# A change to a kernel

A Trainium2 kernel in raw Bass. Each change is traced through the code before it is run; then its result is given, and at the end why.

## The inputs

From the reference program:

~~~python
kernel_name = 'mk_decoder_postln_d2_seqx_r4_6eb10c'
~~~

The reference program's inputs, by name, type and shape:

~~~text
x: float32 [8, 256, 256]
ctx_1024: float32 [8, 256, 256]
fside_BxSxS2_0: float32 [8, 256, 256]
mask_BxS2_bf1: bool [8, 256]
mask_BxSxS2_ik1: int32 [8, 256, 256]
L0_attn_W: float32 [768, 256]
L0_attn_b: float32 [768]
L0_xattn_Wq: float32 [256, 256]
L0_xattn_Wk: float32 [256, 256]
L0_xattn_Wv: float32 [256, 256]
L0_xattn_Wo: float32 [256, 256]
L0_xattn_bo: float32 [256]
L0_xattn_g1: float32 [256]
L0_xattn_b1: float32 [256]
L0_xattn_g2: float32 [256]
L0_xattn_b2: float32 [256]
L0_ffn_n1_w: float32 [256]
L0_ffn_n2_w: float32 [256]
L0_ffn_wq: float32 [256, 256]
L0_ffn_wk: float32 [256, 256]
L0_ffn_wv: float32 [256, 256]
L0_ffn_wo: float32 [256, 256]
L0_ffn_qn_w: float32 [16]
L0_ffn_kn_w: float32 [16]
L0_ffn_gate_w: float32 [4, 256]
L0_ffn_e0_up: float32 [512, 256]
L0_ffn_e0_down: float32 [256, 512]
L0_ffn_e1_w1: float32 [512, 256]
L0_ffn_e1_w2: float32 [512, 256]
L0_ffn_e1_down: float32 [256, 512]
L0_ffn_e2_l1: float32 [512, 256]
L0_ffn_e2_l2: float32 [512, 512]
L0_ffn_e2_l3: float32 [512, 512]
L0_ffn_e2_l4: float32 [256, 512]
L0_ffn_e3_down: float32 [256, 256]
L0_ffn_e3_up: float32 [512, 256]
L0_ffn_e3_out: float32 [256, 512]
L1_attn_ln_w: float32 [256]
L1_attn_ln_b: float32 [256]
L1_attn_Wq: float32 [256, 256]
L1_attn_bq: float32 [256]
L1_attn_Wk: float32 [256, 256]
L1_attn_bk: float32 [256]
L1_attn_Wv: float32 [256, 256]
L1_attn_bv: float32 [256]
L1_attn_Wo: float32 [256, 256]
L1_attn_bo: float32 [256]
L1_xattn_wq_k: float32 [256, 256]
L1_xattn_wq_b: float32 [256]
L1_xattn_wk_k: float32 [256, 256]
L1_xattn_wk_b: float32 [256]
L1_xattn_wv_k: float32 [256, 256]
L1_xattn_wv_b: float32 [256]
L1_xattn_wo_k: float32 [256, 256]
L1_xattn_wo_b: float32 [256]
L1_ffn_wg: float32 [256, 8]
L1_ffn_w1: float32 [8, 256, 1024]
L1_ffn_b1: float32 [8, 1024]
L1_ffn_w2: float32 [8, 1024, 256]
L1_ffn_b2: float32 [8, 256]
~~~

## The kernel

This version passes the check below. Parts that the changes do not touch are left out, as marked.

~~~python
from contextlib import ExitStack
import numpy as np
import concourse.bass as bass
from concourse import mybir
F32 = mybir.dt.float32
BF16 = mybir.dt.bfloat16
I32 = mybir.dt.int32
U32 = mybir.dt.uint32
U8 = mybir.dt.uint8
ALU = mybir.AluOpType
ACT = mybir.ActivationFunctionType
AX = mybir.AxisListType
P = 128
B, S, C = 8, 256, 256
H, D = 16, 16
CC = C // P
TT = S // P
PAIRS = H // 2
LAYERS = 5
STREAMS = 2
HID = 512
E1, DFF, CAP = 8, 1024, int(1.25 * B * S / 8)
KEEP = 192
SKIP = C - KEEP
Q_PARTS = (0, 0, 1, 1, 0, 2)
K_PARTS = (0, 1, 0, 1, 2, 0)
ROWS = 16 * len(Q_PARTS)
SHIFT = 3
LOW = -1.0e30
CAUSAL = (0, 2)
SELF_LN = (1, 2, 3)
class Signal:
    def __init__(self, name, sem, known, step=1):
        self.name, self.sem, self.known, self.step, self.count = name, sem, known, step, 0
    def __call__(self, *label):
        self.count += self.step
        assert self.known["pass"] or not label or (self.name, label) not in self.known, label
        self.known[self.name, label] = self.count
        return self.sem, self.step
    def at(self, *label):
        assert not self.known["pass"] or (self.name, label) in self.known, (self.name, label)
        return self.sem, self.known.get((self.name, label), self.step)
def build(nc, t, known):
    outer = ExitStack()
    with outer:
        x5_dram = nc.dram_tensor("x5_rows", [B * S, C], F32, kind="Internal").ap()
        slots_dram = nc.dram_tensor("slot_rows", [E1 * CAP, C], F32, kind="Internal").ap()
        expert_dram = nc.dram_tensor("expert_rows", [E1 * CAP, C], F32, kind="Internal").ap()
        with ExitStack() as ctx:
            attention_layers(nc, ctx, t, known, x5_dram)
        with ExitStack() as ctx:
            routed_mixture(nc, ctx, t, known, x5_dram, slots_dram, expert_dram)
PARTS, SHIFTED, EXP = PAIRS, PAIRS + 1, PAIRS + 2
def schedule():
    def between(s, l, at=0):
# ... lines 56 to 63 left out
        elif l == 3:
            steps = [["y"], ["y1"], ["yT"], ["w"], ["stat"], ["norm"], [], [], [], ["T", "k", "q"], ["split"]]
        else:
            steps = [["y"], ["y1"], ["yT"], ["w"], ["stat"], ["norm"], [], ["out"]]
        layer = {"T": n, "q": n, "k": n, "v": n, "again": n, "inverse": n, "spread": n, "split": n}
        named = {"y1": ("y", s, l, 1), "Tf": ("T", s, "f", 0)}
        return {at + i: [named.get(x, (x, s, layer.get(x, l), 0)) for x in xs] for i, xs in enumerate(steps)}
    def begin(s, at=0):
        return {at: [("context", s, 0, 0), ("T", s, 0, 0)], at + 1: [("q", s, 0, 0)],
                SHIFTED: [("k", s, 0, 0), ("split", s, 0, 0)]}
    def after_experts(s, at=0):
        steps = [[("stat", s, "f", 0)], [("norm", s, "f", 0)], []] + [[(x, s, 3, 0)] for x in
                                                                      ("T", "q", "k", "again", "split")]
        return {at + i: xs for i, xs in enumerate(steps)}
    def attend(s, l, other):
        for p in range(PAIRS):
            yield ("max", s, l, p)
            yield from other.get(p, ())
        yield ("parts", s, l, 0)
        yield from other.get(PARTS, ())
        yield ("shift", s, l, 0)
        yield ("v", s, l, 0)
        yield from other.get(SHIFTED, ())
        for p in range(PAIRS):
            yield ("exp", s, l, p)
            if p >= 2:
                yield ("mix", s, l, p - 2)
            yield from other.get(EXP + p, ())
        yield ("mix", s, l, PAIRS - 2)
        yield ("mix", s, l, PAIRS - 1)
    def experts(s, other, names):
        places = PLACES[len(names)]
        for n, (name, e) in enumerate(names):
            yield (name, s, 2, e)
            for k in places[n]:
                yield from other.get(k, ())
    FIRST = [("e2a", 0), ("e3b", 0), ("e2b", 0), ("down", 3), ("e2c", 0), ("e1a", 0), ("down", 2), ("e1b", 0),
             ("down", 1)]
    SECOND = [("e0", 0), ("e2a", 0), ("e3a", 0), ("down", 0), ("e2b", 0), ("e3b", 0), ("e2c", 0), ("down", 3),
              ("e1a", 0), ("down", 2), ("e1b", 0), ("down", 1)]
    PLACES = {9: [[0, 1], [2], [3], [4, 5], [6], [9], [], [], []],
# ... lines 105 to 110 left out
    for l in (1, 2):
        order += attend(0, l, between(1, l - 1))
        order += attend(1, l, between(0, l))
    kept = {k: [x for x in v if x[0] not in ("e0", "e3a", "down")] for k, v in between(1, 2, 0).items()}
    order += experts(0, kept, FIRST)
    order += experts(1, after_experts(0), SECOND)
# ... lines 117 to 123 left out
def attention_layers(nc, ctx, t, known, x5_dram):
    def sb(name, shape, dt=F32):
        return ctx.enter_context(nc.sbuf_tensor(name, shape, dt))
    work = []
    def signal(name, step=1):
        sem = ctx.enter_context(nc.semaphore(name))
        work.append(sem)
        return Signal(name, sem, known, step)
# ... lines 132 to 158 left out
    X = [sb(f"x{s}", [P, TT, C]) for s in range(STREAMS)]
    HB = [sb(f"h{s}", [P, TT, C]) for s in range(STREAMS)]
    HT = [sb(f"hT{s}", [P, CC, S]) for s in range(STREAMS)]
    T = [sb(f"t{s}", [P, TT, C]) for s in range(STREAMS)]
    QK = [sb(f"qk{s}", [P, 2, CC, S]) for s in range(STREAMS)]
    SP = sb("split", [P, 6, CC * S], BF16)
    QKS = [sb(f"stack{s}", [ROWS + SHIFT, H // 2, 2, 2, S], BF16) for s in range(STREAMS)]
    V = [sb(f"v{s}", [P, TT, H, 32]) for s in range(STREAMS)]
    GP = [sb(f"gp{s}", [P, TT, S]) for s in range(STREAMS)]
    NQ = [sb(f"nq{s}", [P, TT, S], BF16) for s in range(STREAMS)]
    NK = [sb(f"nk{s}", [P, TT, S], BF16) for s in range(STREAMS)]
    PR = sb("probs", [P, 5, 2, TT, S])
    HIDDEN = [PR[:, k, :, :, :].rearrange("p a b c -> p (a b) c") for k in range(5)]
# ... lines 172 to 175 left out
    ST = [sb(f"st{s}", [P, TT, 6]) for s in range(STREAMS)]
    MV = [sb(f"mv{s}", [P, TT, 2]) for s in range(STREAMS)]
    VE = [sb(f"ve{s}", [P, 2, TT]) for s in range(STREAMS)]
    RSTD = [sb(f"rstd{s}", [P, 2, TT]) for s in range(STREAMS)]
    MX = [sb(f"mx{s}", [P, H, TT]) for s in range(STREAMS)]
    MB = [sb(f"max_parts{s}", [P, TT, 2, SHIFT, H // 2], BF16) for s in range(STREAMS)]
    MT = [sb(f"mT{s}", [SHIFT * H, S], BF16) for s in range(STREAMS)]
    RS = [sb(f"rs{s}", [P, TT, H]) for s in range(STREAMS)]
    NR = [sb(f"nr{s}", [P, TT, 2 * H]) for s in range(STREAMS)]
    NT = [sb(f"nT{s}", [2 * H, S]) for s in range(STREAMS)]
    GT = [sb(f"gt{s}", [P, 10, TT, 4]) for s in range(STREAMS)]
    GM = [sb(f"gmx{s}", [P, 6, TT]) for s in range(STREAMS)]
    SLOT = [ctx.enter_context(nc.psum_tensor(f"slot{i}", [P, TT, S], F32)) for i in range(4)]
    BANK = [ctx.enter_context(nc.psum_tensor(f"bank{i}", [P, 2, S], F32)) for i in range(4)]
    bank_filled = signal("bank_filled")
# ... lines 191 to 193 left out
    dve_read = signal("dve_read")
    exped = signal("exped")
    maxed = signal("maxed")
    dve_step = signal("dve_step")
    act_step = signal("act_step")
    pool_step = signal("pool_step")
    dve_chain = signal("dve_chain")
    pool_chain = signal("pool_chain")
# ... lines 202 to 208 left out
    consts_in = ctx.enter_context(nc.semaphore("consts_in"))
    weights_in = [ctx.enter_context(nc.semaphore(f"weights_in{l}")) for l in range(LAYERS + 1)]
    arrived = ctx.enter_context(nc.semaphore("arrived"))
    rounds_ended = ctx.enter_context(nc.semaphore("rounds_ended"))
    released = ctx.enter_context(nc.semaphore("released"))
    COL = {n: i for i, n in enumerate(
        ["g1", "b1", "g2", "b2", "n1", "n2", "lw", "lb", "bqA", "bkA", "bqD", "bkD", "bqE", "bkE", "qn"])}
    GAIN = {1: ("g1", "b1"), 2: ("n1", None), 3: ("lw", "lb"), "f": ("n2", None)}
    QB = {0: "bqA", 3: "bqD", 4: "bqE"}
    KB = {0: "bkA", 3: "bkD", 4: "bkE"}
    def col(name, c=0):
        i = 2 * COL[name] + c
        return cols[:, i:i + 1]
    VROW = {0: 0, 3: 2, 4: 4}
    OROW = {1: 1, 3: 3, 4: 5}
# ... lines 224 to 230 left out
    CONSTS = [(ident, "ident"), (rope_swap, "rope_swap"), (head_sum, "head_sum"), (head_spread, "head_spread"), (rope_cos, "rope_cos"),
              (rope_sin, "rope_sin"), (cols, "cols"), (rows, "rows"), (gate, "gate"), (prefer, "prefer")]
    EXPERTS = [(up0, "up0"), (l1, "l1"), (l2, "l2"), (downs, "downs"), (down3, "down3"), (l3, "l3"), (up3, "up3"),
               (up1a, "up1a"), (up1b, "up1b")]
    with nc.Block() as block:
# ... lines 236 to 251 left out
        def _(pool):
            pool.memset(neg_half[:, :, :], -0.5)
            pool.memset(eps_col[:, :], eps_f)
            pool.memset(sum_cols[:, 0:D], 0.0)
            pool.memset(sum_cols[:, D:32], 1.0)
        @block.vector
        def _(dve):
            for s in range(STREAMS):
                dve.memset(QKS[s][ROWS:ROWS + SHIFT, :, 1, :, :], 1.0)
            dve.memset(ones_row[:, :], 1.0)
            dve.wait_ge(consts_in, 16 * (len(CONSTS) + 2))
            dve.tensor_copy(ident_b[:, :], ident[:, :])
            dve.tensor_copy(causal_q[:, :], X[0][:, 0, 0:P])
            dve.tensor_copy(causal_k[:, :], X[0][:, 1, 0:P])
            for name in ("bqA", "bqD", "bqE", "qn"):
                at = cols[:, 2 * COL[name]:2 * COL[name] + (1 if name == "qn" else 2)]
                dve.tensor_scalar(at, at, 0.25, None, ALU.mult)
    block = ctx.enter_context(nc.Block())
    ROUNDS = B // STREAMS
    SCHEDULE = schedule()
    def finish(eng, i):
        eng.drain()
        eng.sem_inc(arrived, 1)
        eng.wait_ge(released, i + 1)
    def bank_of(*label):
        return BANK[known.get(("bank", label), 0)]
    def slot_of(*label):
        return SLOT[known.get(("slot", label), 0)]
    def mixing(s, l, p):
        return mixed.at(s, l, p) if p % 2 == 0 else bank_filled.at("o", s, l, p // 2)
    READER = {"T": act_read, "TC": act_read, "q": act_read, "k": act_read, "neg": act_read, "sums": act_read, "inverse": act_read, "q2": dve_read, "k2": dve_read, "o": act_read,
              "y": dve_read, "yT": act_read, "w": dve_read, "gate": dve_read, "e0": act_read, "e1a": act_read,
              "e1b": dve_read, "e2a": act_read, "e2b": act_read, "e2c": act_read, "e3a": act_read, "e3b": act_read,
              "down": dve_read}
    def reader(label):
        kind, s, l = label[:3]
        if kind == "v":
            return dve_read if l in VROW else act_read
        return READER[kind]
    @block.tensor
    def _(pe):
# ... lines 293 to 295 left out
        def bank(*label):
            at = turns["bank"] % 4
            turns["bank"] += 1
            if last_in_bank[at] is not None:
                pe.wait_ge(*reader(last_in_bank[at]).at(*last_in_bank[at]))
            last_in_bank[at] = label
            known["bank", label] = at
            return BANK[at]
        def slot(phase, *label):
            k = turns["slot"] % len(SLOT)
            turns["slot"] += 1
            if last_in_slot[k] is not None:
                was, lab = last_in_slot[k]
                pe.wait_ge(*(maxed if was == "max" else exped).at(*lab))
            last_in_slot[k] = (phase, label)
            known["slot", (phase, *label)] = k
            return SLOT[k]
        def transposes(label, src):
            ps = bank(*label)
            for c in range(CC):
                for tt in range(TT):
                    mm = pe.transpose(ps[:, c, tt * P:(tt + 1) * P], src[:, tt, c * P:(c + 1) * P], ident[:, :])
            mm.then_inc(*bank_filled(*label))
        def turn(s, l):
            if l == 0:
                pe.wait_ge(*x_in[s].at())
                transposes(("T", s, l), X[s])
                return
            pe.wait_ge(*dve_step.at("h", s, l))
            transposes(("T", s, l), X[s] if l == 4 else HB[s])
        def turn_context(s):
            pe.wait_ge(*dve_step.at("hc", s))
            transposes(("TC", s, 0), HB[s])
        def source(s, l):
            if l == 1:
                pe.wait_ge(*act_read.at("TC", s, 0))
                return GP[s]
            if l == 4:
                pe.wait_ge(*ctx_in[s].at(4))
                return T[s]
            return HT[s]
        def project(kind, s, l, w, src):
            ps = bank(kind, s, l)
            for co in range(CC):
                for ci in range(CC):
                    mm = pe.matmul(ps[:, co, :], proj[:, w, ci, co * P:(co + 1) * P], src[:, ci, :],
                                   start=ci == 0, stop=ci == CC - 1)
            mm.then_inc(*bank_filled(kind, s, l))
        def project_rows(kind, s, l, w, src):
            ps = bank(kind, s, l)
            for tt in range(TT):
                for ci in range(CC):
                    mm = pe.matmul(ps[:, tt, :], src[:, ci, tt * P:(tt + 1) * P], proj[:, w, ci, :],
                                   start=ci == 0, stop=ci == CC - 1)
            mm.then_inc(*bank_filled(kind, s, l))
        def rotary_partners(s, l):
            for n, kind in enumerate(("q", "k")):
                pe.wait_ge(*act_read.at(kind, s, l))
                ps = bank(kind + "2", s, l)
                pe.matmul(ps[:, :, :], rope_swap[:, :], QK[s][:, n, :, :], start=True, stop=True)\
                    .then_inc(*bank_filled(kind + "2", s, l))
        def head_sums(s):
            ps = bank("sums", s, 2)
            pe.wait_ge(*act_step.at("sqk", s))
            for tt in range(TT):
                for n in range(2):
                    for c in range(CC):
                        at = (n * CC + c) * (H // CC)
                        mm = pe.matmul(ps[:, tt, at:at + H // CC], (HB, T)[n][s][:, c, tt * P:(tt + 1) * P],
                                       head_sum[:, :], start=True, stop=True)
            mm.then_inc(*bank_filled("sums", s, 2))
        def turn_inverses(s):
            ps = bank("inverse", s, 2)
            pe.wait_ge(*dve_step.at("inverse", s))
            for tt in range(TT):
                mm = pe.transpose(ps[0:2 * H, 0, tt * P:(tt + 1) * P], NR[s][:, tt, :], ident[:, :])
            mm.then_inc(*bank_filled("inverse", s, 2))
        def spread_inverses(s):
            pe.wait_ge(*act_read.at("inverse", s, 2))
            for n, kind in enumerate(("q", "k")):
                ps = bank(kind + "2", s, 2)
                for c in range(CC):
                    mm = pe.matmul(ps[:, c, :], head_spread[:, n * CC + c, :], NT[s][:, :], start=True, stop=True)
                mm.then_inc(*bank_filled(kind + "2", s, 2))
        def scores_for_max(s, l, p):
            if p == 0:
                pe.wait_ge(*stack_in[s].at(l, len(Q_PARTS) - 1))
                if l == 1:
                    pe.wait_ge(*pool_step.at("m_row", s))
            for h in (2 * p, 2 * p + 1):
                ps = slot("max", s, l, h)
                for qt in range(TT):
                    n = (qt + 1) * P if l in CAUSAL else S
                    masked = l in CAUSAL or l in (1, 4)
                    mm = pe.matmul(ps[:, qt, 0:n], queries(s, h)[0:ROWS, qt * P:(qt + 1) * P],
                                   keys(s, h)[0:ROWS, 0:n], start=True, stop=not masked)
                    if l in CAUSAL:
                        mm = pe.matmul(ps[:, qt, qt * P:n], ident_b[:, :], causal_q[:, :],
# ... lines 394 to 399 left out
        def turn_maxima(s, l):
            ps = bank("neg", s, l)
            out = ps[:, 0, :].bitcast(BF16)
            pe.wait_ge(*dve_step.at("parts", s, l))
            for qt in range(TT):
                mm = pe.transpose(out[0:SHIFT * H, qt * P:(qt + 1) * P],
                                  MB[s][:, qt, :, :, :].rearrange("p a b c -> p (a b c)"), ident_b[:, :])
            mm.then_inc(*bank_filled("neg", s, l))
        def scores_for_exp(s, l, p):
            if p == 0:
                pe.wait_ge(*shift_in[s].at(l, 1))
            for h in (2 * p, 2 * p + 1):
                ps = slot("exp", s, l, h)
                for kt in range(TT):
                    q0 = kt * P if l in CAUSAL else 0
                    masked = l in CAUSAL or l == 4
                    mm = pe.matmul(ps[:, kt, q0:S], keys(s, h)[:, kt * P:(kt + 1) * P],
                                   queries(s, h)[:, q0:S], start=True, stop=not masked)
                    if l in CAUSAL:
                        mm = pe.matmul(ps[:, kt, kt * P:(kt + 1) * P], ident_b[:, :], causal_k[:, :],
# ... lines 420 to 423 left out
        def mix_values(s, l, p):
# ... lines 425 to 429 left out
            if l == 4:
                pe.wait_ge(*dve_step.at("weighted", s, p))
                pe.wait_ge(*pool_step.at("weighted", s, p))
            k = p % 3
            for a in range(2):
# ... lines 435 to 437 left out
                if l == 4:
                    for kt in range(TT):
                        pe.matmul(out, sum_cols[:, :], PR[:, k, a, kt, :], start=kt == 0, stop=False)
                    for kt in range(TT):
                        mm = pe.matmul(out, V[s][:, kt, h, :], PR[:, 3 + p % 2, a, kt, :], start=False,
                                       stop=kt == TT - 1)
                else:
                    for kt in range(TT):
                        q0 = kt * P if l in CAUSAL else 0
                        mm = pe.matmul(out[:, q0:S], V[s][:, kt, h, :], PR[:, k, a, kt, q0:S],
                                       start=kt == 0, stop=kt == TT - 1)
            if p % 2 == 0:
                mm.then_inc(*mixed(s, l, p))
            else:
                mm.then_inc(*bank_filled("o", s, l, p // 2))
        def turn_outputs(s, l, qt):
            if qt == 0:
                pe.wait_ge(*act_read.at("o", s, l, PAIRS // 2 - 1))
            O = QK[s][:, :, :, :].rearrange("p a b c -> p (a b) c")
            ps = bank("y", s, l, qt)
            for g in range(4):
                mm = pe.transpose(ps[:, g // 2, (g % 2) * P:(g % 2 + 1) * P], O[:, g, qt * P:(qt + 1) * P],
                                  ident[:, :])
            mm.then_inc(*bank_filled("y", s, l, qt))
        def expert(kind, s, w, src, kc, halves=2):
            for half in range(halves):
                ps = bank(kind, s, 2, half)
                for j in range(2):
                    o = (2 * half + j) * P
                    for k in range(kc):
                        mm = pe.matmul(ps[:, j, :], w[:, k, o:o + P], src[:, k, :], start=k == 0, stop=k == kc - 1)
                mm.then_inc(*bank_filled(kind, s, 2, half))
        def expert_down(s, e, src):
            ps = bank("down", s, 2, e)
            for tt in range(TT):
                for k in range(4):
                    mm = pe.matmul(ps[:, tt, 0:KEEP], src[:, k, tt * P:(tt + 1) * P], downs[:, e, k, :],
                                   start=k == 0, stop=k == 3)
            mm.then_inc(*bank_filled("down", s, 2, e))
        with pe.Fori(0, ROUNDS) as i:
            for step, s, l, n in SCHEDULE:
# ... lines 479 to 488 left out
                elif step == "v":
                    project_rows("v", s, l, wv(l), source(s, l))
                elif step == "again" and l == 2:
                    head_sums(s)
                elif step == "inverse":
                    turn_inverses(s)
                elif step == "spread":
                    spread_inverses(s)
                elif step == "again" and l == 3:
                    rotary_partners(s, l)
                elif step == "max":
# ... lines 500 to 508 left out
                elif step == "yT":
                    pe.wait_ge(*dve_read.at("y", s, l, TT - 1))
                    transposes(("yT", s, l), HB[s])
                elif step == "w" and l > 0:
                    pe.wait_ge(*act_read.at("yT", s, l))
                    project_rows("w", s, l, wo(l), HT[s])
                elif step == "gate":
                    pe.wait_ge(weights_in[LAYERS], 16 * len(EXPERTS))
                    pe.wait_ge(*act_read.at("T", s, "f"))
                    ps = bank("gate", s, 2)
                    for tt in range(TT):
                        for ci in range(CC):
                            mm = pe.matmul(ps[:, tt, 0:4], HT[s][:, ci, tt * P:(tt + 1) * P], gate[:, ci, :],
                                           start=ci == 0, stop=ci == CC - 1)
                    mm.then_inc(*bank_filled("gate", s, 2))
# ... lines 524 to 549 left out
    def _(act):
        free = {k: None for k in range(5)}
        def take(k, reader_is_through):
            if free[k] is not None:
                act.wait_ge(*free[k])
            free[k] = reader_is_through
        def read_turned(kind, s, l, dst, names):
            act.wait_ge(*bank_filled.at(kind, s, l))
            ps = bank_of(kind, s, l)
            if names is None:
                act.activation(dst[:, :, :], ps[:, :, :], ACT.Copy).then_inc(*act_read(kind, s, l))
                return
            gain, bias = names
            for c in range(CC):
                a = act.activation(dst[:, c, :], ps[:, c, :], ACT.Identity, scale=col(gain, c),
                                   bias=col(bias, c) if bias else 0.0)
            a.then_inc(*act_read(kind, s, l))
        def read_projected(kind, s, l):
            n = "qk".index(kind)
            act.wait_ge(*bank_filled.at(kind, s, l))
            if l == 0:
                act.wait_ge(*pool_step.at("nk", s))
            ps = bank_of(kind, s, l)
            scale = 0.25 if kind == "q" and l != 2 else 1.0
            bias = (QB, KB)[n].get(l)
            part = SP[:, 3 * n, :].rearrange("p (c t) -> p c t", c=CC)
            if l == 2:
                act.wait_ge(*dve_step.at("x", s, l))
                act.activation((HB, T)[n][s][:, :, :], ps[:, :, :], ACT.Square).then_inc(*act_step("sq" + kind, s))
            if bias is None:
                if l == 2:
                    scale = col("qn", n)
                else:
                    act.activation(part, ps[:, :, :], ACT.Identity, scale=scale)
                a = act.activation(QK[s][:, n, :, :], ps[:, :, :], ACT.Identity, scale=scale)
            else:
                for c in range(CC):
                    if l != 3:
                        act.activation(part[:, c, :], ps[:, c, :], ACT.Identity, bias=col(bias, c), scale=scale)
                    a = act.activation(QK[s][:, n, c, :], ps[:, c, :], ACT.Identity, bias=col(bias, c), scale=scale)
            a.then_inc(*act_read(kind, s, l))
        def exponentials(s, l, p):
            take(p % 3, mixing(s, l, p))
            for a in range(2):
# ... lines 594 to 597 left out
                if l in CAUSAL or l == 1:
                    for kt in range(TT):
                        q0 = kt * P if l in CAUSAL else 0
                        e = act.activation(dst[:, kt, q0:S], ps[:, kt, q0:S], ACT.Exp,
                                           bias=m_col[s][:, kt:kt + 1] if l == 1 else 0.0)
                else:
                    e = act.activation(dst, ps[:, :, :], ACT.Exp)
                e.then_inc(*exped(s, l, h))
        def hidden(kind, s, k, func, through, halves=2):
            take(k, through)
            for half in range(halves):
                act.wait_ge(*bank_filled.at(kind, s, 2, half))
                act.activation(HIDDEN[k][:, 2 * half:2 * half + 2, :], bank_of(kind, s, 2, half)[:, :, :], func)\
                   .then_inc(*act_read(kind, s, 2, half))
        with act.Fori(0, ROUNDS) as i:
            for step, s, l, n in SCHEDULE:
                if step == "T":
                    read_turned("T", s, l, HT[s], GAIN.get(l))
                elif step == "context":
                    read_turned("TC", s, 0, GP[s], ("g2", "b2"))
                elif step in ("q", "k"):
                    read_projected(step, s, l)
                elif step == "v" and l not in VROW:
                    act.wait_ge(*bank_filled.at("v", s, l))
                    for tt in range(TT):
                        a = act.activation(V[s][:, tt, :, 0:D],
                                           bank_of("v", s, l)[:, tt, :].rearrange("p (h d) -> p h d", d=D), ACT.Copy)
                    a.then_inc(*act_read("v", s, l))
                elif step == "again" and l == 2:
                    act.wait_ge(*bank_filled.at("sums", s, l))
                    act.activation(NR[s][:, :, :], bank_of("sums", s, l)[:, :, 0:2 * H], ACT.Sqrt, bias=eps_col[:, :],
                                   scale=1.0 / D).then_inc(*act_read("sums", s, l))
                elif step == "inverse":
                    act.wait_ge(*bank_filled.at("inverse", s, l))
                    act.activation(NT[s][:, :], bank_of("inverse", s, l)[0:2 * H, 0, :], ACT.Copy)\
                       .then_inc(*act_read("inverse", s, l))
                elif step == "shift":
                    act.wait_ge(*bank_filled.at("neg", s, l))
# ... lines 636 to 639 left out
                elif step == "mix" and n % 2 == 1:
                    act.wait_ge(*bank_filled.at("o", s, l, n // 2))
                    O = QK[s][:, :, :, :].rearrange("p a b c -> p (a b) c")
# ... lines 643 to 645 left out
                elif step == "route":
                    act.wait_ge(*dve_step.at("gate_sub", s))
                    act.activation(GT[s][:, 1, :, :], GT[s][:, 0, :, :], ACT.Exp).then_inc(*act_step("gate_exp", s))
                elif step == "e0":
# ... lines 650 to 664 left out
    def _(dve):
        def then(ins):
            ins.then_inc(*dve_chain())
            dve.wait_ge(dve_chain.sem, dve_chain.count)
        def later(ins):
            ins.then_inc(*dve_chain())
            return dve_chain.count
        def read(count):
            dve.wait_ge(dve_chain.sem, count)
        def statistics(s, src, label, mean_square):
            for tt in range(TT):
                a = dve.bn_stats(ST[s][:, tt, :], src[:, tt, :])
            then(a)
            for tt in range(TT):
                a = dve.bn_aggr(MV[s][:, tt, :], ST[s][:, tt, :])
            if mean_square:
                then(a)
                then(dve.tensor_tensor(VE[s][:, 0, :], MV[s][:, :, 0], MV[s][:, :, 0], ALU.mult))
                a = dve.tensor_tensor(MV[s][:, :, 1], VE[s][:, 0, :], MV[s][:, :, 1], ALU.add)
            a.then_inc(*dve_step("stat", *label))
        def centred(s, src, dst, which):
            for tt in range(TT):
                a = dve.tensor_scalar(dst[:, tt, :], src[:, tt, :], MV[s][:, tt, 0:1], RSTD[s][:, which, tt:tt + 1],
                                      ALU.subtract, ALU.mult)
            return a
        def normalise(s, l, after):
            dve.wait_ge(*pool_step.at("rstd", s, l))
            if after in SELF_LN:
                centred(s, T[s], HB[s], 1).then_inc(*dve_step("h", s, after))
                centred(s, T[s], X[s], 0).then_inc(*dve_step("x", s, after))
            else:
                centred(s, T[s], X[s], 0).then_inc(*dve_step("h", s, after))
        def read_values(s, l):
            dve.wait_ge(*bank_filled.at("v", s, l))
            ps = bank_of("v", s, l)
            dve.wait_ge(*pool_step.at("v_zeros" if l == 4 else "v_ones", s))
            for tt in range(TT):
                a = dve.tensor_tensor(V[s][:, tt, :, 0:D], ps[:, tt, :].rearrange("p (h d) -> p h d", d=D),
                                      rows[:, VROW[l], :].rearrange("p (h d) -> p h d", d=D), ALU.add)
            a.then_inc(*dve_read("v", s, l))
        def partners(s, l):
            for n, kind in enumerate(("q", "k")):
                dve.wait_ge(*bank_filled.at(kind + "2", s, l))
                sin = rope_sin[:, :].unsqueeze(1).to_broadcast([P, CC, S])
                dve.tensor_tensor((HB, T)[n][s][:, :, :], bank_of(kind + "2", s, l)[:, :, :], sin, ALU.mult)\
                   .then_inc(*dve_read(kind + "2", s, l))
        def rotate(s, l):
            done = []
            for n, kind in enumerate(("q", "k")):
                dve.wait_ge(*dve_read.at(kind + "2", s, l))
                dve.wait_ge(*pool_step.at("cos" + kind, s, l))
                done.append(later(dve.tensor_tensor(QK[s][:, n, :, :], QK[s][:, n, :, :], (HB, T)[n][s][:, :, :],
                                                    ALU.add)))
            return done
        def normalise_heads(s, l):
            for n, kind in enumerate(("q", "k")):
                dve.wait_ge(*bank_filled.at(kind + "2", s, l))
                dve.wait_ge(*act_read.at(kind, s, l))
                dve.tensor_tensor(QK[s][:, n, :, :], QK[s][:, n, :, :], bank_of(kind + "2", s, l)[:, :, :], ALU.mult)\
                   .then_inc(*dve_read(kind + "2", s, l))
        def split(s, l):
            full = [QK[s][:, n, :, :].rearrange("p a b -> p (a b)") for n in range(2)]
            part = [[SP[:, 3 * n + j, :] for j in range(3)] for n in range(2)]
            whole = l in (2, 3)
            done = rotate(s, l) if l == 3 else None
            for n, kind in enumerate("qk"):
                if whole:
                    if l == 3:
                        read(done[n])
                    else:
                        dve.wait_ge(*dve_read.at(kind + "2", s, l))
                    then(dve.tensor_copy(part[n][0], full[n]))
                else:
                    dve.wait_ge(*act_read.at(kind, s, l))
                then(dve.tensor_tensor(full[n], full[n], part[n][0], ALU.subtract))
                then(dve.tensor_copy(part[n][1], full[n]))
                a = dve.tensor_tensor(part[n][2], full[n], part[n][1], ALU.subtract)
            a.then_inc(*dve_step("split", s, l))
        def maximum(s, l, p):
            for h in (2 * p, 2 * p + 1):
                dve.wait_ge(*slot_filled.at("max", s, l, h))
                ps = slot_of("max", s, l, h)
                if l in CAUSAL:
                    for qt in range(TT):
                        a = dve.tensor_reduce(MX[s][:, h, qt:qt + 1], ps[:, qt, 0:(qt + 1) * P], AX.X, ALU.max)
                else:
                    a = dve.tensor_reduce(MX[s][:, h, :], ps[:, :, :], AX.X, ALU.max)
                a.then_inc(*maxed(s, l, h))
        def maxima_parts(s, l):
            m = MX[s][:, :, :].rearrange("p (h a) q -> p q a h", a=2)
            dve.wait_ge(*maxed.at(s, l, H - 1))
            then(dve.tensor_scalar(MB[s][:, :, :, 0, :], m, -1.0, None, ALU.mult))
            then(dve.tensor_tensor(m, m, MB[s][:, :, :, 0, :], ALU.add))
            then(dve.tensor_scalar(MB[s][:, :, :, 1, :], m, -1.0, None, ALU.mult))
            then(dve.tensor_tensor(m, m, MB[s][:, :, :, 1, :], ALU.add))
            dve.tensor_scalar(MB[s][:, :, :, 2, :], m, -1.0, None, ALU.mult).then_inc(*dve_step("parts", s, l))
        def outputs(s, l, qt):
            dve.wait_ge(*bank_filled.at("y", s, l, qt))
            ps = bank_of("y", s, l, qt)[:, :, :].rearrange("p a (b e) -> p (a b) e", e=32)
            then(dve.reciprocal(RS[s][:, qt, :].unsqueeze(2), ps[:, :, D:D + 1]))
            dst = HB[s][:, qt, :].rearrange("p (h d) -> p h d", d=D)
            dve.tensor_tensor(dst, ps[:, :, 0:D], RS[s][:, qt, :].unsqueeze(2).to_broadcast([P, H, D]), ALU.mult)\
               .then_inc(*dve_read("y", s, l, qt))
        def residual(s, l):
            t_, x_ = T[s][:, :, :], X[s][:, :, :]
            if l == 0:
                dve.wait_ge(*dve_read.at("y", s, l, TT - 1))
                then(dve.tensor_tensor(t_, x_, HB[s][:, :, :], ALU.add))
                return
            dve.wait_ge(*bank_filled.at("w", s, l))
            ps = bank_of("w", s, l)
            if l == 2:
                dve.tensor_copy(T[s][:, :, 0:SKIP], X[s][:, :, 0:SKIP])
                dve.tensor_tensor(T[s][:, :, SKIP:C], ps[:, :, SKIP:C], X[s][:, :, SKIP:C], ALU.add)\
                   .then_inc(*dve_read("w", s, l))
            else:
                dve.wait_ge(*pool_step.at("xb", s, l))
                dve.tensor_tensor(t_, ps[:, :, :], x_, ALU.add).then_inc(*dve_read("w", s, l))
            dve.wait_ge(*dve_read.at("w", s, l))
        def routing(s):
            g = lambda k: GT[s][:, k, :, :]
            m = lambda k: GM[s][:, k, :]
            wide = lambda k: GM[s][:, k, :].unsqueeze(2).to_broadcast([P, TT, 4])
            dve.wait_ge(*dve_read.at("gate", s, 2))
            then(dve.tensor_tensor(g(3), g(2), wide(0), ALU.is_equal))
            then(dve.tensor_tensor(g(3), g(3), prefer[:, :, :], ALU.mult))
            then(dve.tensor_reduce(m(1), g(3), AX.X, ALU.max))
            then(dve.tensor_tensor(g(4), prefer[:, :, :], wide(1), ALU.is_equal))
# ... lines 793 to 809 left out
        def read_gate(s):
            dve.wait_ge(*bank_filled.at("gate", s, 2))
            dve.tensor_scalar(GT[s][:, 2, :, :], bank_of("gate", s, 2)[:, :, 0:4], 3.4028235e38, -3.4028235e38,
                              ALU.min, ALU.max).then_inc(*dve_read("gate", s, 2))
            dve.wait_ge(*dve_read.at("gate", s, 2))
            then(dve.tensor_reduce(GM[s][:, 0, :], GT[s][:, 2, :, :], AX.X, ALU.max))
            dve.tensor_tensor(GT[s][:, 0, :, :], GT[s][:, 2, :, :],
                              GM[s][:, 0, :].unsqueeze(2).to_broadcast([P, TT, 4]), ALU.subtract)\
               .then_inc(*dve_step("gate_sub", s))
        def add_expert(s, e):
            dve.wait_ge(*bank_filled.at("down", s, 2, e))
            ps = bank_of("down", s, 2, e)
            for tt in range(TT):
                acc = T[s][:, tt, SKIP:C]
                a = dve.scalar_tensor_tensor(out=acc, in0=ps[:, tt, 0:KEEP], scalar=GT[s][:, 9, tt, e:e + 1], in1=acc,
                                             op0=ALU.mult, op1=ALU.add)
            a.then_inc(*dve_read("down", s, 2, e))
            dve.wait_ge(*dve_read.at("down", s, 2, e))
        with dve.Fori(0, ROUNDS) as i:
            for step, s, l, n in SCHEDULE:
                if step == "context":
                    dve.wait_ge(*ctx_in[s].at(0))
                    statistics(s, HB[s], (s, "c"), False)
                    dve.wait_ge(*pool_step.at("rstd", s, "c"))
                    centred(s, HB[s], HB[s], 0).then_inc(*dve_step("hc", s))
                elif step == "v" and l in VROW:
                    read_values(s, l)
                elif step == "again" and l == 2:
                    dve.wait_ge(*act_read.at("sums", s, l))
                    dve.reciprocal(NR[s][:, :, :], NR[s][:, :, :]).then_inc(*dve_step("inverse", s))
                elif step == "spread":
                    normalise_heads(s, l)
                elif step == "again" and l == 3:
                    partners(s, l)
                elif step == "split":
                    split(s, l)
                elif step == "max":
                    maximum(s, l, n)
                elif step == "parts":
                    maxima_parts(s, l)
                elif step == "exp" and l == 4:
                    dve.wait_ge(*exped.at(s, l, 2 * n))
                    dve.wait_ge(*group_in[s].at())
# ... lines 853 to 856 left out
                    dve.tensor_tensor(PR[:, 3 + n % 2, 0, :, :], PR[:, n % 3, 0, :, :], GP[s][:, :, :], ALU.mult)\
                       .then_inc(*dve_step("weighted", s, n))
                elif step == "y":
                    outputs(s, l, n)
                elif step == "w":
                    residual(s, l)
                elif step == "stat":
                    statistics(s, T[s], (s, l), l == 2)
                elif step == "norm" and l == 2:
                    dve.wait_ge(*pool_step.at("rstd", s, 2))
                    for tt in range(TT):
                        a = dve.tensor_scalar(HB[s][:, tt, :], T[s][:, tt, :], RSTD[s][:, 0, tt:tt + 1], None, ALU.mult)
                    a.then_inc(*dve_step("h", s, "f"))
                    dve.wait_ge(*dve_step.at("h", s, "f"))
                    then(dve.tensor_tensor(T[s][:, :, :], T[s][:, :, :], X[s][:, :, :], ALU.add))
                elif step == "norm":
                    normalise(s, l, 3 if l == "f" else l + 1)
                elif step == "gate":
                    read_gate(s)
# ... lines 876 to 887 left out
    @block.gpsimd
    def _(pool):
        def then(ins):
            ins.then_inc(*pool_chain())
            pool.wait_ge(pool_chain.sem, pool_chain.count)
        def inverse_roots(s, l, eps, again=None):
            pool.wait_ge(*dve_step.at("stat", s, l))
            a = pool.tensor_scalar(VE[s][:, 0, :], MV[s][:, :, 1], eps, None, ALU.add)
            n = 1
            if again is not None:
                a = pool.tensor_scalar(VE[s][:, 1, :], MV[s][:, :, 1], 1.0 + again, eps * again, ALU.mult, ALU.add)
                n = 2
            then(a)
            pool.tensor_tensor(RSTD[s][:, 0:n, :], VE[s][:, 0:n, :], neg_half[:, 0:n, :], ALU.pow)\
                .then_inc(*pool_step("rstd", s, l))
        with pool.Fori(0, ROUNDS) as i:
            for s in range(STREAMS):
                pool.memset(V[s][:, :, :, D:32], 1.0).then_inc(*pool_step("v_ones", s))
            for step, s, l, n in SCHEDULE:
                if step == "context":
                    inverse_roots(s, "c", eps_n)
                    pool.wait_ge(*mask_in[s].at("all"))
                    for dst, src in ((NQ[s], QK[s][:, 0, :, :]), (NK[s], QK[s][:, 1, :, :])):
                        a = pool.tensor_scalar(dst[:, :, :], src.bitcast(I32), 1.0e9, -1.0e9, ALU.mult, ALU.add)
                    a.then_inc(*pool_step("nk", s))
                    then(pool.tensor_scalar(m_col[s][:, :], m_u8[s][:, :], -LOW, LOW, ALU.mult, ALU.add))
                    pool.tensor_scalar(m_row[s][:, :], mr_u8[s][:, :], -LOW, LOW, ALU.mult, ALU.add)\
                        .then_inc(*pool_step("m_row", s))
                    pool.wait_ge(*pool_step.at("m_row", s))
                elif step == "stat":
                    if l == 2:
                        inverse_roots(s, l, eps_f)
                    else:
                        inverse_roots(s, l, eps_n, {0: eps_n, 1: eps_f, "f": eps_n}.get(l))
                elif step == "q" and l == 4:
                    pool.wait_ge(*mixing(s, 3, PAIRS - 1))
                    pool.memset(V[s][:, :, :, D:32], 0.0).then_inc(*pool_step("v_zeros", s))
                elif step == "again" and l == 3:
                    for k, kind in enumerate(("q", "k")):
                        pool.wait_ge(*bank_filled.at(kind + "2", s, l))
                        qk = QK[s][:, k, :, :]
                        pool.tensor_tensor(qk, qk, rope_cos[:, :].unsqueeze(1).to_broadcast([P, CC, S]), ALU.mult)\
                            .then_inc(*pool_step("cos" + kind, s, l))
                elif step == "exp" and l == 4:
                    pool.wait_ge(*exped.at(s, l, 2 * n + 1))
                    pool.wait_ge(*group_in[s].at())
                    if n >= 2:
                        pool.wait_ge(*mixing(s, l, n - 2))
                    elif s == 1:
                        pool.wait_ge(*mixing(0, l, PAIRS - 2 + n))
                    pool.tensor_tensor(PR[:, 3 + n % 2, 1, :, :], PR[:, n % 3, 1, :, :], GP[s][:, :, :], ALU.mult)\
                        .then_inc(*pool_step("weighted", s, n))
                elif step == "split" and l in OROW:
                    pool.wait_ge(*dve_step.at("h" if l == 4 else "x", s, l))
                    pool.wait_ge(*bank_filled.at("T", s, l))
                    x_ = X[s][:, :, :]
                    if l == 3:
                        then(pool.tensor_tensor(x_, x_, x_, ALU.add))
                    b_ = rows[:, OROW[l], :].unsqueeze(1).to_broadcast([P, TT, C])
                    pool.tensor_tensor(x_, x_, b_, ALU.add).then_inc(*pool_step("xb", s, l))
            finish(pool, i)
    @block.sync
    def _(sp):
        flat = "b p t c -> (b p) t c"
        def stack(s, l):
            sp.wait_ge(*dve_step.at("split", s, l))
            for j, (a, b) in enumerate(zip(Q_PARTS, K_PARTS)):
                sp.dma_start(QKS[s][D * j:D * (j + 1), :, :, :, :], SP[:, a:3 + b + 1:3 + b - a, :])\
                    .then_inc(*stack_in[s](l, j))
        with sp.Fori(0, ROUNDS) as i:
# ... lines 958 to 966 left out
            for step, s, l, n in SCHEDULE:
# ... lines 968 to 970 left out
                elif step == "shift":
                    sp.wait_ge(*act_read.at("neg", s, l))
                    for a in range(2):
                        rows_of = MT[s][a * SHIFT * PAIRS:(a + 1) * SHIFT * PAIRS, :]
                        sp.dma_start(QKS[s][ROWS:ROWS + SHIFT, :, 0, a, :], rows_of).then_inc(*shift_in[s](l, a))
                elif step == "T" and l == 2:
                    sp.wait_ge(*bank_filled.at("v", s, 1))
                    sp.dma_start(GP[s][:, :, :], t["gpT"][at].rearrange(flat)).then_inc(*group_in[s]())
                elif step == "norm" and l == 3:
                    sp.wait_ge(*dve_step.at("h", s, 4))
                    sp.dma_start(T[s][:, :, :], t["ctxT"][at].rearrange(flat)).then_inc(*ctx_in[s](4))
                elif step == "out":
                    sp.wait_ge(*dve_step.at("h", s, LAYERS))
                    rows_out = x5_dram.rearrange("(b t p) c -> b p t c", t=TT, p=P)[at]
                    sp.dma_start(rows_out.rearrange(flat), X[s][:, :, :]).then_inc(*x_out(s))
# ... lines 986 to 991 left out
def routed_mixture(nc, ctx, t, known, x5_dram, slots_dram, expert_dram):
    def sb(name, shape, dt=F32):
        return ctx.enter_context(nc.sbuf_tensor(name, shape, dt))
    def signal(name, step=1):
        return Signal(name, ctx.enter_context(nc.semaphore(name)), known, step)
    G = B * S // P
    SLOTS = E1 * CAP
    ST = SLOTS // P
    CH = [(0, P), (P, P), (2 * P, CAP - 2 * P)]
    FC = DFF // P
# ... lines 1002 to 1027 left out
    ve = sb("ve2", [P, G])
    rstd = sb("rstd2", [P, G])
    half = sb("neg_half2", [P, G])
    BANK = [ctx.enter_context(nc.psum_tensor(f"pbank{i}", [P, 512], F32)) for i in range(8)]
# ... lines 1032 to 1057 left out
    UPS = [BANK[k] for k in range(2, 5)]
    DOWNS = [BANK[k] for k in range(5, 8)]
# ... lines 1060 to 1066 left out
        def weights(e):
            if e >= 2:
                sp.wait_ge(*pe_down.at(e - 2, 2))
            sp.dma_start(w1[e % 2][:, :, :], t["w1"][e]).then_inc(*w_in[e % 2](e, 1))
            sp.dma_start(w2[e % 2][:, :, :], t["w2"][e]).then_inc(*w_in[e % 2](e, 2))
# ... lines 1072 to 1088 left out
    def logits(pe, g):
        pe.wait_ge(*act_turned.at(g))
        for ci in range(CC):
            mm = pe.matmul(BANK[2][:, g * E1:(g + 1) * E1], xt[:, g % 2, ci, :], wg[:, ci, :],
                           start=ci == 0, stop=ci == CC - 1)
        mm.then_inc(*pe_logits(g))
# ... lines 1095 to 1165 left out
    def _(dve):
        def then(ins):
            ins.then_inc(*dve_chain())
            dve.wait_ge(dve_chain.sem, dve_chain.count)
        def wide(k):
            return red[:, k, :].unsqueeze(2).to_broadcast([P, G, E1])
        L = lambda k: lg[:, k, :, :]
        R = lambda k: red[:, k, :]
# ... lines 1174 to 1181 left out
        then(dve.tensor_reduce(R(0), L(2), AX.X, ALU.max))
        dve.tensor_tensor(L(0), L(2), wide(0), ALU.subtract).then_inc(*dve_done("sub"))
        then(dve.tensor_tensor(L(3), L(2), wide(0), ALU.is_equal))
        then(dve.tensor_tensor(L(3), L(3), prefer[:, :, :], ALU.mult))
# ... lines 1186 to 1228 left out
        a.then_inc(*dve_done("stats"))
        dve.wait_ge(*pool_done.at("rstd"))
        for g in range(G):
            dve.tensor_scalar(back[:, g, :], x5[:, g, :], mv[:, g, 0:1], rstd[:, g:g + 1], ALU.subtract, ALU.mult)\
               .then_inc(*dve_out(g))
    @block.gpsimd
    def _(pool):
# ... lines 1236 to 1253 left out
        pool.wait_ge(pool_chain.sem, pool_chain.count)
        pool.tensor_tensor(rstd[:, :], ve[:, :], half[:, :], ALU.pow).then_inc(*pool_done("rstd"))
def layouts(inp):
    a = {k: np.asarray(v) for k, v in inp.items()}
# ... lines 1258 to 1318 left out
def program(nc, arrays, known):
    t = {}
    for name, v in arrays.items():
        t[name] = nc.dram_tensor(f"in_{name}", v.shape, mybir.dt.from_np(v.dtype), kind="ExternalInput").ap()
    t["out"] = nc.dram_tensor("out_x", [B * S, C], F32, kind="ExternalOutput").ap()
    for name in ("x", "ctx", "ctxT"):
        t[name] = t[name].rearrange("b (t p) c -> b p t c", p=P)
    build(nc, t, known)
    return nc
def kernel(**inputs):
    import concourse.bacc as bacc
    from concourse.bass_utils import run_bass_kernel_spmd
    arrays = layouts(inputs)
    known = {"pass": False}
    program(bacc.Bacc("TRN2", target_bir_lowering=False, num_devices=1), arrays, known)
    known["pass"] = True
    nc = program(bacc.Bacc("TRN2", target_bir_lowering=False, num_devices=1), arrays, known)
    r = run_bass_kernel_spmd(nc, [{f"in_{k}": v for k, v in arrays.items()}], core_ids=[0])
    return r.results[0]["out_x"].reshape(B, S, C)
~~~

## The check

Each version is built for the chip and then run in the instruction-level simulator with its race detector on. The run must end, and the outputs must be finite and agree with the reference within bounds. A version can fail by a data race, a semaphore race, a deadlock, NaN or inf, wrong values, a read of memory that it has not written, or a refusal by the build. The simulator fills memory that was never written with NaN and refuses most reads of bytes that still belong to an earlier tile. The race detector takes semaphore waits and drains, with what follows from them, as order. Queue order serves between TensorE's matmuls and transposes, except in the row-tile case below; on another engine it does not order a compute instruction's write after an earlier compute instruction's read, whatever the distance. It also counts as data races, when nothing orders them, two engines on one PSUM bank and 32-partition quadrant, reads included; two matmuls from different row tiles of one tiling mode into one bank and quadrant; and two Pool instructions in which different Q7 cores both read or both write the same 16 partitions, the cores being counted from each operand's start partition. A wait on an engine's compute instruction covers its earlier compute instructions. Most reads of SBUF or PSUM bytes last written under another tensor's name are refused, padding included.

## Change 1, to the kernel above

~~~diff
--- before.py
+++ after.py
@@ -80,9 +80,10 @@
             yield ("max", s, l, p)
             yield from other.get(p, ())
         yield ("parts", s, l, 0)
+        yield ("v", s, l, 0)
         yield from other.get(PARTS, ())
         yield ("shift", s, l, 0)
-        yield ("v", s, l, 0)
+        yield ("v read", s, l, 0)
         yield from other.get(SHIFTED, ())
         for p in range(PAIRS):
             yield ("exp", s, l, p)
@@ -574,7 +575,7 @@
             bias = (QB, KB)[n].get(l)
             part = SP[:, 3 * n, :].rearrange("p (c t) -> p c t", c=CC)
             if l == 2:
-                act.wait_ge(*dve_step.at("x", s, l))
+                act.wait_ge(*pool_step.at("x", s, l))
                 act.activation((HB, T)[n][s][:, :, :], ps[:, :, :], ACT.Square).then_inc(*act_step("sq" + kind, s))
             if bias is None:
                 if l == 2:
@@ -617,7 +618,7 @@
                     read_turned("TC", s, 0, GP[s], ("g2", "b2"))
                 elif step in ("q", "k"):
                     read_projected(step, s, l)
-                elif step == "v" and l not in VROW:
+                elif step == "v read" and l not in VROW:
                     act.wait_ge(*bank_filled.at("v", s, l))
                     for tt in range(TT):
                         a = act.activation(V[s][:, tt, :, 0:D],
@@ -691,7 +692,6 @@
             dve.wait_ge(*pool_step.at("rstd", s, l))
             if after in SELF_LN:
                 centred(s, T[s], HB[s], 1).then_inc(*dve_step("h", s, after))
-                centred(s, T[s], X[s], 0).then_inc(*dve_step("x", s, after))
             else:
                 centred(s, T[s], X[s], 0).then_inc(*dve_step("h", s, after))
         def read_values(s, l):
@@ -774,6 +774,7 @@
             dve.wait_ge(*bank_filled.at("w", s, l))
             ps = bank_of("w", s, l)
             if l == 2:
+                dve.wait_ge(*pool_step.at("x", s, 2))
                 dve.tensor_copy(T[s][:, :, 0:SKIP], X[s][:, :, 0:SKIP])
                 dve.tensor_tensor(T[s][:, :, SKIP:C], ps[:, :, SKIP:C], X[s][:, :, SKIP:C], ALU.add)\
                    .then_inc(*dve_read("w", s, l))
@@ -832,7 +833,7 @@
                     statistics(s, HB[s], (s, "c"), False)
                     dve.wait_ge(*pool_step.at("rstd", s, "c"))
                     centred(s, HB[s], HB[s], 0).then_inc(*dve_step("hc", s))
-                elif step == "v" and l in VROW:
+                elif step == "v read" and l in VROW:
                     read_values(s, l)
                 elif step == "again" and l == 2:
                     dve.wait_ge(*act_read.at("sums", s, l))
@@ -900,6 +901,11 @@
             then(a)
             pool.tensor_tensor(RSTD[s][:, 0:n, :], VE[s][:, 0:n, :], neg_half[:, 0:n, :], ALU.pow)\
                 .then_inc(*pool_step("rstd", s, l))
+        def centred(s, l, after):
+            for tt in range(TT):
+                a = pool.tensor_scalar(X[s][:, tt, :], T[s][:, tt, :], MV[s][:, tt, 0:1], RSTD[s][:, 0, tt:tt + 1],
+                                       ALU.subtract, ALU.mult)
+            a.then_inc(*pool_step("x", s, after))
         with pool.Fori(0, ROUNDS) as i:
             for s in range(STREAMS):
                 pool.memset(V[s][:, :, :, D:32], 1.0).then_inc(*pool_step("v_ones", s))
@@ -919,6 +925,9 @@
                         inverse_roots(s, l, eps_f)
                     else:
                         inverse_roots(s, l, eps_n, {0: eps_n, 1: eps_f, "f": eps_n}.get(l))
+                        if l in (0, 1, "f"):
+                            pool.wait_ge(*pool_step.at("rstd", s, l))
+                            centred(s, l, 3 if l == "f" else l + 1)
                 elif step == "q" and l == 4:
                     pool.wait_ge(*mixing(s, 3, PAIRS - 1))
                     pool.memset(V[s][:, :, :, D:32], 0.0).then_inc(*pool_step("v_zeros", s))
@@ -938,7 +947,7 @@
                     pool.tensor_tensor(PR[:, 3 + n % 2, 1, :, :], PR[:, n % 3, 1, :, :], GP[s][:, :, :], ALU.mult)\
                         .then_inc(*pool_step("weighted", s, n))
                 elif step == "split" and l in OROW:
-                    pool.wait_ge(*dve_step.at("h" if l == 4 else "x", s, l))
+                    pool.wait_ge(*(dve_step.at("h", s, l) if l == 4 else pool_step.at("x", s, l)))
                     pool.wait_ge(*bank_filled.at("T", s, l))
                     x_ = X[s][:, :, :]
                     if l == 3:
~~~

### Trace

1. The diff, hunk by hunk.
 - `attend`: `("v", s, l, 0)` moves up to just after `parts`. A new step `"v read"` stands where `v` stood, after `shift`. This touches BANK rotation and the `v` labels.
 - `read_projected`, l == 2: the wait before the Square into HB/T changes from `dve_step` "x" to `pool_step` "x".
 - ACT: the V copy for l 1 and 2 moves to `"v read"`.
 - `normalise`: the DVE write of X[s] and its `dve_step("x", ...)` are removed.
 - `residual`, l == 2: gains a wait on `pool_step` ("x", s, 2).
 - DVE: `read_values` moves to `"v read"`.
 - Pool: a new `centred` reads T, MV, RSTD and writes X[s].
 - Pool `stat`: for l in (0, 1, "f") it waits for rstd, then calls `centred`.
 - Pool `split`: the wait becomes `pool_step` "x" for l 1 and 3.

2. The `v` move on TensorE. `project_rows("v", ...)` takes a bank one group earlier. V[s] itself is written at the same schedule point as before, by ACT or DVE, after `bank_filled.at("v", s, l)`. That wait also covers earlier TensorE instructions, so earlier mixes that read V[s] are finished. Sources: HT[s] was already needed by q and k. For l = 1, `source` waits on `act_read` "TC". For l = 4 it waits on `ctx_in[s].at(4)`, whose DMA is issued at `norm` l == 3, earlier in the order.

3. Can the earlier `v` deadlock on banks? There are four BANKs. Between `v` and `"v read"`, TensorE takes `v`, the banks of the PARTS group, and possibly `neg`. A cycle would need a fourth later bank on which DVE or ACT depends before `"v read"`. For l == 3 the printed `between` list is empty at index 8, if `at` is 0. The lists for layers 0 to 2 are left out, as are lines 500 to 508. The printed lines show no cycle; this stays a small unknown.

4. Legality of the Pool operation. `pool.tensor_scalar(X[s][:, tt, :], T[s][:, tt, :], MV..., RSTD..., ALU.subtract, ALU.mult)` has all operands in SBUF, with two [P, 1] fp32 scalars of the same dtype. No PSUM is involved. RSTD is written by Pool under a preceding wait on "rstd". MV comes from DVE under `dve_step` "stat". Nothing unwritten is read.

5. Is the Pool write of X[s] ordered after earlier readers of X[s]? For l = 0 the DVE residual reads X and precedes `stat`, on which Pool waits. The TensorE transposes of X are covered through DVE's later wait on `bank_filled` "y". For l = 1 the residual precedes `stat` likewise. For "f", `then(dve.tensor_tensor(T, T, X, ALU.add))` in `norm` l == 2 precedes the "f" statistics. Ordered in all three.

6. Later users of X. Layer 1: the Pool `split` waits on "x", and the residual waits on "xb". Layer 2: the residual waits on `pool_step` "x", 2. Layer 3: Pool `split` waits on "x", 3, and the residual waits on "xb". All ordered.

7. The removed block took DVE's own reading of T with it; Pool now reads T. Who overwrites T[s] after each Pool read?
 - After x, 1: the layer 1 residual writes T following a wait on `pool_step.at("xb", s, 1)`, a later Pool instruction. Ordered.
 - After x, 2: the ACT Square for k writes T[s] and waits on `pool_step.at("x", s, 2)`. Ordered.
 - After x, 3: the first writer is `partners(s, 3)` on DVE, whose n = 1 trip writes `(HB, T)[1][s]`, which is T[s].

8. Is that last write held behind Pool's read? In that trip `partners` waits only on `bank_filled.at("k2", s, 3)`. TensorE's `rotary_partners` increments that after `act_read.at("k", s, 3)`. ACT's `read_projected` at l = 3 waits on `bank_filled` "k"; its "x" wait lies under `if l == 2`, and the `nk` wait under l == 0. The projection comes from HT, thus from `act_read` "T", from `bank_filled` "T", and from `dve_step.at("h", s, 3)`. DVE's `h` waits on `pool_step` "rstd", which Pool increments before `centred`. So the chain reaches Pool only at rstd, one step short of the read.

9. Could another Pool wait cover it, since a wait on a later Pool instruction would? For stream 0, `after_experts(0)` puts stat at 0, norm at 1, T at 3, q at 4, k at 5, again at 6, split at 7, threaded through `experts(1, ...)`. The Pool schedule branches are printed whole: context, stat, q at l == 4, again at l == 3, exp at l == 4, split in OROW. Between ("stat", 0, "f") and ("again", 0, 3) the other steps are stream 1's expert steps, none of which Pool acts on. After "x" the next Pool increment is "cosq" for (0, 3), on which DVE waits only in `rotate`, at `split`, after `partners` has written T[0].

10. Do left-out DVE or ACT lines possibly supply the wait? Pool's "x" signal is new with this diff, so an unchanged line cannot wait on it. No other Pool increment exists in that window short of the cos ones, and the printed TensorE, ACT and DVE bodies for q, k and again do not use those. The left-out parts of `schedule` do not alter the printed `after_experts` order.

11. Before the change both accesses to T[0] were DVE's, and DVE's waits on its own later instructions (`dve_read` "down" in `add_expert`, for instance) covered the read. Such waits say nothing of Pool. The engines run independently and are ordered only through semaphores, as the Trainium skill's architecture overview states.

12. MV and RSTD rewritten while Pool reads them? The next statistics of a stream come after the residual, which waits on "xb" (l 1, 3) or "x" (l 2). Those close.

13. Weighing. The bank rotation carries a slight deadlock risk in unseen lines. The unordered pair on T[0] is definite in the graph: Pool `centred(0, "f", 3)` reads T[0], and DVE `partners(0, 3)` writes it with nothing between. Even if Pool is normally finished in time, the detector counts order, not timing. The forecast is a data race on T, first met at stream 0's layer 3 in round one.

Verdict before the run: it fails with a data race (chance of passing: 8 in 100).

### Result

The version failed with a data race.

~~~text
RaceCondition: Single-core race (core 0)
WRITE(t0) without proper synchronization with prior op READ(t0) which is Pool instruction #53, but this WRITE is only synchronized with Pool instructions through #52.
Prior Instruction I-5003 :  PL TensorScalarPtr wait:S[pool_step]>=21 out=[dt.float32@x0_set:[[512, 128], [1, 256]]] in=[dt.float32@t0_set:[[512, 128], [1, 256]], dt.float32@mv0_set:[[4, 128], [1, 1]], dt.float32@rstd0_set:[[4, 128], [1, 1]]] op0=AluOpType.subtract reverse0=False op1=AluOpType.mult reverse1=False apply_transpose=False is_tensor_scalar_addr=False is_scalar_tensor_tensor=False is_tensor_tensor_scan=False negate_second_output=False 
Current Instruction I-4488 : DVE TensorTensor wait:S[bank_filled]>=122 out=[dt.float32@t0_set:[[512, 128], [1, 512]]] in=[dt.float32@bank1_set:[[512, 128], [1, 512]], dt.float32@rope_sin_set:[[256, 128], [0, 2], [1, 256]]] op=AluOpType.mult  update:S[dve_read]++1
~~~

## Trying a fix

Steps 7 to 10 found this fault: Pool #53, I-5003, is the `t0` read in `centred`, and DVE I-4488 is the `partners` write behind `bank_filled` 122, covering Pool only through #52. DVE must wait for ("x", s, 3) before that write; only `partners` needs it.

~~~diff
--- before.py
+++ after.py
@@ -704,4 +704,5 @@
             a.then_inc(*dve_read("v", s, l))
         def partners(s, l):
+            dve.wait_ge(*pool_step.at("x", s, l))
             for n, kind in enumerate(("q", "k")):
                 dve.wait_ge(*bank_filled.at(kind + "2", s, l))
~~~

The wait counts the last `centred` instruction, so both Pool reads of `T[s]` end before `partners` writes it, in both streams. Pool reaches that signal after statistics and `rstd`, with no need of `partners`, so no cycle arises. Layers 1 and 2 already wait on "xb" or "x". No memory is added. What remains is a later fault hidden by the first, chiefly in the earlier `v` bank turn and the left-out schedule lines. Chance of passing: 88 in 100.

The patched version passed the check.

The run confirms that the message's race is gone and that no second fault shows in the simulator; the patched version was not run on a chip. The patch cures the fault and keeps the whole change. It orders slightly more than the fault needs: the q trip of `partners` writes HB[s], which Pool's `centred` does not touch, yet it now waits too. A wait before the k trip alone would also serve.

## Why change 1 failed

The deciding rule, that only waits and drains, with what follows from them, order different engines, comes from the stated check. In the passing kernel the read of T[0] for X[0] was DVE's own, and a later DVE wait on DVE's own increments, likely in the stream 1 expert steps, covered it. The Trainium skill's architecture overview calls unsynchronised access by two engines a real hazard, so a late Pool read on a chip could take overwritten T (not run).

The trace in hindsight. The forecast was right, by the real cause. Step 7 named the writer and step 8 decided it: the chain "reaches Pool only at rstd". Step 8 took the route through TensorE and ACT; DVE's own "rstd" wait in `normalise` gives the same limit directly. Step 9 used the printed `after_experts` order, but the places in `PLACES` for the second expert run are left out, so the printed lines do not show where the self-wait of `add_expert`, which step 11 offers as an example and which is itself printed, falls in that order. The bank-rotation doubt of step 3 is settled for the simulator: the patched version keeps the moved `v` and passes.

To carry over. When a read moves from one engine to another, find the next writer of the buffer that is read and check that its waits, with what follows from them, reach an increment on the moved read itself or on a later compute instruction of the new engine, or one on or behind a later drain of it, not merely one placed before the read, such as "rstd" here.
